# A change to a kernel

A Trainium2 kernel in raw Bass. Each change is traced through the code before it is run; then its result is given, and at the end why.

## The inputs

The reference program's inputs, by name, type and shape:

~~~text
L0_attn_x: float32 [4, 512, 128]
L0_attn_ln_g: float32 [128]
L0_attn_ln_b: float32 [128]
L0_attn_mh_g: float32 [8, 64]
L0_attn_mh_b: float32 [8, 64]
L0_attn_W_up_l: float32 [256, 128]
L0_attn_b_up_l: float32 [256]
L0_attn_W_up_r: float32 [512, 128]
L0_attn_b_up_r: float32 [512]
L0_attn_W_down: float32 [128, 512]
L0_attn_b_down: float32 [128]
L0_attn_conv_w: float32 [4]
L0_attn_conv_b: float32 []
L0_attn_W_skip: float32 [512, 256]
L0_attn_b_skip: float32 [512]
L0_attn_W_i: float32 [8, 256]
L0_attn_b_i: float32 [8]
L0_attn_W_f: float32 [8, 256]
L0_attn_b_f: float32 [8]
L0_attn_W_o: float32 [512, 256]
L0_attn_b_o: float32 [512]
L0_attn_W_q: float32 [512, 256]
L0_attn_b_q: float32 [512]
L0_attn_W_k: float32 [512, 256]
L0_attn_b_k: float32 [512]
L0_attn_W_v: float32 [512, 256]
L0_attn_b_v: float32 [512]
L0_ffn_w_router: float32 [128, 8]
L0_ffn_w1: float32 [8, 128, 512]
L0_ffn_b1: float32 [8, 512]
L0_ffn_w2: float32 [8, 512, 128]
L0_ffn_b2: float32 [8, 128]
~~~

## The kernel

This version passes the check below. Parts that the changes do not touch are left out, as marked.

~~~python
import math
from contextlib import ExitStack
import concourse.bass as bass
from concourse import mybir
F32 = mybir.dt.float32
F32R = mybir.dt.float32r
BF16 = mybir.dt.bfloat16
I32 = mybir.dt.int32
U32 = mybir.dt.uint32
ALU = mybir.AluOpType
ACT = mybir.ActivationFunctionType
AX_X = mybir.AxisListType.X
P = 128
# ... lines 14 to 16 left out
NC = 4
S = NC * P
NE = 8
F = 512
# ... lines 21 to 27 left out
H = 8
HD = 64
HID = H * HD
NP_ = H // 2
# ... lines 32 to 40 left out
CONST = {}
# ... lines 42 to 55 left out
class Steps:
    def __init__(self, eng, sem):
        self.eng, self.sem, self.base, self.n = eng, sem, 0, 0
    def did(self, ins):
        ins.then_inc(self.sem, 1)
        self.n += 1
    def do(self, ins):
        self.did(ins)
        self.eng.wait_ge(self.sem, self.base + self.n)
    def settle(self):
        self.eng.wait_ge(self.sem, self.base + self.n)
    def loop(self, i, per):
        self.before = self.base + self.n
        self.base, self.n, self.per = self.before + i * per, 0, per
# ... lines 70 to 72 left out
def macaron(nc, x, consts, colpack, rowpack, w_router, w1, w2, b2, wul, wult, wurt, wqt, wkt, wskt, wvt, wot,
# ... lines 74 to 79 left out
    with ExitStack() as ctx:
        def sb(name, shape, dt=F32):
            return ctx.enter_context(nc.sbuf_tensor(name, shape, dt))
        def sem(name):
            return ctx.enter_context(nc.semaphore(name))
        bank = [ctx.enter_context(nc.psum_tensor(f"bank{i}", [P, 512], F32)) for i in range(8)]
        with ExitStack() as first:
            def whole(name, shape):
                return first.enter_context(nc.sbuf_tensor(name, shape, F32))
# ... lines 89 to 119 left out
        WOT = sb("WOT", [P, 2, HID])
# ... lines 121 to 123 left out
        IDB = sb("IDB", [P, P], BF16)
        MASKB = sb("MASKB", [P, 512], BF16)
# ... lines 126 to 128 left out
        SELQ = sb("SELQ", [P, NC, H * P], BF16)
# ... lines 130 to 143 left out
        LNA = sb("LNA", [P, 8, NT])
# ... lines 145 to 184 left out
        M3 = sb("M3", [P, P], BF16)
# ... lines 186 to 197 left out
        MINB = sb("MINB", [P, NC, NP_])
        E1 = sb("E1", [P, NP_, P])
        QS = sb("QS", [P, NP_, P])
        KW = sb("KW", [P, 2, H, HD])
        VX = sb("VX", [P, 2, H, HD + 1])
# ... lines 203 to 210 left out
            return XN1[:, t, SLOT:SHARE] if f == 1 and t >= NT - 2 else X[:, t, :]
        SK = [HT[:, i, :, :].rearrange("p c t -> p (c t)") for i in range(2)] + [SK23[:, i, :] for i in range(2)]
        DT = WVT[:, :, :].rearrange("p i (m t) -> p i m t", t=P)
        PT = WOT[:, :, :].rearrange("p i (m t) -> p i m t", t=P)
        w1r_flat = W1R[:, :, :].rearrange("p i n -> p (i n)")
        H2 = w1r_flat[:, 0:HID].rearrange("p (h d) -> p h d", h=H)
        SQ = w1r_flat[:, HID:2 * HID].rearrange("p (h d) -> p h d", h=H)
        CS = sb("CS", [P, NP_, HD + 1])
        DN = sb("DN", [P, 2, 2, NP_])
        HS = sb("HS", [P, 4, H])
        OUT = sb("OUT", [P, HID])
        B2R = OUT[:, :].rearrange("p (j d) -> p j d", j=RING)
        OUTT = sb("OUTT", [P, FC, P])
        CREDIT = sb("CREDIT", [1, 13])
        x_loaded = [sem(f"x_loaded_{q}") for q in range(4)]
        first_loaded, consts_loaded, cols_loaded = sem("first_loaded"), sem("consts_loaded"), sem("cols_loaded")
        ffn_loaded, folds_loaded, attn_loaded = sem("ffn_loaded"), sem("folds_loaded"), sem("attn_loaded")
        router_sum, router_ready = sem("router_sum"), sem("router_ready")
        cleared, constants_cast = sem("cleared"), sem("constants_cast")
        counted, picks_ready, ones_made = sem("counted"), sem("picks_ready"), sem("ones_made")
        bif_scaled, bif_full, carry_ready = sem("bif_scaled"), sem("bif_full"), sem("carry_ready")
        fill_made = sem("fill_made")
        slots_filled = [sem(f"slots_filled_{f}") for f in range(2)]
        dve_step, pool_step = sem("dve_step"), sem("pool_step")
        def per_ffn(name):
            return [sem(f"{name}_{f}") for f in range(2)]
        def per_ffn_ring(name, n=RING):
            return [[sem(f"{name}_{f}_{i}") for i in range(n)] for f in range(2)]
        var_ready, rstd_ready, xn_ready = per_ffn("var_ready"), per_ffn("rstd_ready"), per_ffn("xn_ready")
        shift_ready = per_ffn("shift_ready")
        xt_full, xt_copied, logits_full = per_ffn("xt_full"), per_ffn("xt_copied"), per_ffn("logits_full")
        shifted, exp_ready, onehot_ready = per_ffn("shifted"), per_ffn("exp_ready"), per_ffn("onehot_ready")
        ranks_full, pos_ready, scattered = per_ffn("ranks_full"), per_ffn("pos_ready"), per_ffn("scattered")
        scattered_early, roots_ready = sem("scattered_early"), sem("roots_ready")
        x_copied, share_ready = [sem(f"x_copied_{i}") for i in range(2)], sem("share_ready")
        experts_ready = sem("experts_ready")
        eid_ready, xb_loaded = per_ffn("eid_ready"), per_ffn_ring("xb_loaded")
        xbt_full, xbt_copied, w1_copied = per_ffn("xbt_full"), per_ffn("xbt_copied"), per_ffn("w1_copied")
        idx_copied = per_ffn("idx_copied")
        h_full, relu_act, relu_dve = per_ffn("h_full"), per_ffn("relu_act"), per_ffn("relu_dve")
        y_full, y_ready, y_sent = per_ffn("y_full"), per_ffn("y_ready"), per_ffn_ring("y_sent")
        y_loaded, ffn_done = [sem(f"y_loaded_{q}") for q in range(4)], sem("ffn_done")
        folds_ready, fold_full, folds_split = sem("folds_ready"), sem("fold_full"), sem("folds_split")
        skip_bias_ready = sem("skip_bias_ready")
        attn_consts = sem("attn_consts")
        w2_loaded, w_high, w_low = sem("w2_loaded"), sem("w_high"), sem("w_low")
        xt_high, xc_high, xc_low = sem("xt_high"), sem("xc_high"), sem("xc_low")
        a_var, a_rstd, z_ready, first_z_ready = sem("a_var"), sem("a_rstd"), sem("z_ready"), sem("first_z_ready")
        z_shift_ready = sem("z_shift_ready")
        pj_full, pj_free = sem("pj_full"), [sem(f"pj_free_{i}") for i in range(2)]
        tr_full, tr_free = sem("tr_full"), sem("tr_free")
        tanh_ready, xc_ready, rows_ready = sem("tanh_ready"), sem("xc_ready"), sem("rows_ready")
        rth_ready, m3_ready = sem("rth_ready"), sem("m3_ready")
        dm_full, dm_free, st_full, pt_ready = sem("dm_full"), sem("dm_free"), sem("st_full"), sem("pt_ready")
        hv_full, hv_read, cs_ready, qs_ready = sem("hv_full"), sem("hv_read"), sem("cs_ready"), sem("qs_ready")
        cen_ready, sq_ready, hvar_ready = sem("cen_ready"), sem("sq_ready"), sem("hvar_ready")
        hn_ready, outg_ready = sem("hn_ready"), sem("outg_ready")
        cs_copied = sem("cs_copied")
        PJ = bank[0:2]
        TR, DM = bank[2], bank[3]
        SB = bank[4:6]
        NB_ = bank[6:8]
        EARLY_LOGITS, EARLY_RANKS = PJ[1], PJ[0]
        LATE_LOGITS, LATE_RANKS = bank[6], bank[7]
        PJ_USES = ["z", "x0", "x1", "v0", "o0", "gates", "r0", "q0", "q1", "q2", "q3", "k0", "k1", "k2", "k3", "s0",
                   *(f"{what}{c}" for c in range(1, NC) for what in "vors")]
        NPJ = len(PJ_USES)
        LAST_USES = [*PJ_USES, "xt0", "xt1", "xt2", "lg", "rk"]
        def pj_uses(b):
            return LAST_USES if isinstance(b, int) and b == NB - 1 else PJ_USES
        TR_USES = ["k0", "k1", "u0", "k2", "u1", "o0", "d0", "u2", "o1", "d1", "o2", "d2", "o3", "d3"]
        NTR = len(TR_USES)
        def pj_bank(use):
            return LAST_USES.index(use) % 2
        def pj_full_at(b, use):
            return pj_full, b * NPJ + pj_uses(b).index(use) + 1
        def pj_read_at(b, use):
            return pj_free[pj_bank(use)], b * (NPJ // 2) + pj_uses(b).index(use) // 2 + 2
        DM_USES = ["carry", "columns", *(f"{what}{c}" for c in range(NC) for what in ("even", "odd", "state"))]
        NDM = len(DM_USES)
        def dm_full_at(b, use):
            return dm_full, b * NDM + DM_USES.index(use) + 1
        def dm_read_at(b, use):
            return dm_free, b * NDM + DM_USES.index(use) + 2
        def tr_at(b, use):
            return b * NTR + TR_USES.index(use) + 1
        def tr_read_at(b, use):
            return tr_free, tr_at(b, use) + 1
        def tr_full_at(b, use):
            return tr_full, tr_at(b, use)
        block = ctx.enter_context(nc.Block())
        def over_blocks(eng, turn, between=None, after=()):
            for j in range(RING):
                turn(j, j, 0)
                if j < len(after):
                    after[j]()
            if between:
                between()
            with eng.Fori(1, NBLK // RING) as n:
                for j in range(RING):
                    turn(RING * n + j, j, n)
            for j in range(NBLK % RING):
                turn(NBLK // RING * RING + j, j, NBLK // RING)
        GROUPS = [[(0, NT // 2), (NT // 2, NT)], [(0, NT - 4), (NT - 4, NT)]]
        TAIL = NBLK // RING * RING
        @block.sync
        def _(sp):
            for q in range(4):
                sp.dma_start(X[:, 4 * q:4 * q + 4, :], x_v[:, 4 * q:4 * q + 4, :]).then_inc(x_loaded[q], 16)
            sp.wait_ge(fill_made, 1)
            sp.wait_ge(x_loaded[3], 16)
            sp.dma_start(slots[0].rearrange("(p k) w -> p k w", p=P), FILL).then_inc(slots_filled[0], 16)
            for dst, src in ((WULT[:, :], wult), (WURT[:, :], wurt), (WVT[:, :, :], wvt), (WOT[:, :, :], wot),
                             (WIFT[:, :, :], wift)):
                sp.dma_start(dst, src).then_inc(folds_loaded, 16)
            sp.dma_start(COLS[:, :], colpack).then_inc(cols_loaded, 16)
            sp.dma_start(BROWS[0:1, :], rowpack[0:NBROW].unsqueeze(0)).then_inc(cols_loaded, 16)
            sp.dma_start(ROWS[:, :], rowpack[NBROW:NBROW + NROW].partition_broadcast(P)).then_inc(cols_loaded, 16)
            sp.dma_start(K[:, FIRST:], consts[:, FIRST:KEPT]).then_inc(consts_loaded, 16)
            sp.dma_start(W1[:, :, :], w1).then_inc(ffn_loaded, 16)
            sp.dma_start(W2[:, :, :, :], w2).then_inc(ffn_loaded, 16)
            sp.dma_start(B2[:, :, :], b2.partition_broadcast(P)).then_inc(ffn_loaded, 16)
            for f in range(2):
                if f == 1:
                    for i in range(NFILL):
                        rows = slots[1][i * FROWS * P:(i + 1) * FROWS * P, :]
                        rows = rows.rearrange("(p k) w -> p k w", p=P)
                        for at in (0, SLOT):
                            sp.dma_start(rows[:, :, at:at + SLOT], FILL1[:, :, :]).then_inc(slots_filled[1], 16)
                    sp.wait_ge(*pj_full_at(NB - 1, "s3"))
                    sp.wait_ge(*tr_read_at(NB - 2, "d3"))
                    sp.dma_start(XN1[:, 0:EARLY, SLOT:SHARE], X[:, 0:EARLY, :]).then_inc(x_copied[0], 16)
                    sp.dma_start(W2[:, :, :, :], w2).then_inc(w2_loaded, 16)
                    sp.wait_ge(*tr_read_at(NB - 1, "d1"))
                    sp.dma_start(XN1[:, EARLY:NT - 2, SLOT:SHARE], X[:, EARLY:NT - 2, :]).then_inc(x_copied[1], 16)
                def row_of(k):
                    if f == 1:
# ... lines 348 to 381 left out
        def _(pool):
# ... lines 383 to 385 left out
            def count(at, pattern, base, per_partition):
                n = math.prod(num for _, num in pattern)
                return g.iota(IO[:, at:at + n], pattern, base=base, channel_multiplier=per_partition,
# ... lines 389 to 410 left out
            def ffn(f):
                if f == 0:
# ... lines 413 to 417 left out
                    g.memset(VX[:, :, :, :], 1.0).then_inc(cleared, 1)
# ... lines 419 to 479 left out
        def _(act):
# ... lines 481 to 494 left out
            def layer_norm(f, group):
                act.wait_ge(shift_ready[f], group + 1)
                for t in range(*GROUPS[f][group]):
# ... lines 498 to 501 left out
                    a.activation(XN[f][:, t, 0:D], x_at(f, t), ACT.Identity, scale=LNA[:, 5, t:t + 1],
                                 bias=LNA[:, 6, t:t + 1]).then_inc(xn_ready[f], 1)
            def exponentials(f, lo, hi):
                act.wait_ge(shifted[f], 2 if lo else 1)
                a.activation(EX[:, lo:hi, :], EX[:, lo:hi, :], ACT.Exp).then_inc(exp_ready[f], 1)
# ... lines 507 to 518 left out
            def ffn(f):
# ... lines 520 to 527 left out
                if f == 0:
# ... lines 529 to 533 left out
                    a.activation(IDB[:, :], ident, ACT.Copy)
                    a.activation(TRIB[:, :], const("tri"), ACT.Copy)
                    a.activation(ONESB[:, :], const("ones"), ACT.Copy)
                    a.activation(MASKB[:, :], const("mask"), ACT.Copy)
                    act.wait_ge(picks_ready, 1)
                    a.activation(SELQ[:, :, :].rearrange("p c (h s) -> p (c h) s", h=H),
# ... lines 540 to 550 left out
                def relu(k, j):
                    act.wait_ge(h_full[f], 2 * k + 1)
                    for c in range(2 + f):
                        ins = a.activation(HT[:, j % 2, c, :], bank[2 + j % 2][:, c * P:(c + 1) * P], ACT.Relu,
                                           bias=W1R[:, j % 2, F + c:F + c + 1])
# ... lines 556 to 569 left out
            def z_scaled(b):
                act.wait_ge(z_shift_ready, b)
                for j in range(4):
                    t = X[:, bass.ds(b * 4 + j, 1), 1:].rearrange("p a d -> p (a d)")
                    ins = a.activation(ZB[:, j, 1:], t, ACT.Identity, scale=LA[:, 7, j:j + 1], bias=LA[:, 8, j:j + 1])
# ... lines 575 to 577 left out
                a.activation(XTH[:, :], PJ[0][:, :], ACT.Copy).then_inc(xt_high, 1)
            def head_silu(b):
                act.wait_ge(xc_ready, b + 1)
                for j in range(2):
                    act.wait_ge(*pj_full_at(b, f"x{j}"))
                    i = pj_bank(f"x{j}")
                    a.activation(YH[:, j, :], PJ[i][:, :], ACT.Identity, scale=0.5, bias=HBX[:, j:j + 1])\
                     .then_inc(pj_free[i], 1)
                act.wait_ge(*pj_read_at(b, "x0"))
                act.wait_ge(*pj_read_at(b, "x1"))
                a.activation(TH, YH, ACT.Tanh).then_inc(tanh_ready, 1)
            def round_xc(b):
                act.wait_ge(xc_ready, b + 2)
                a.activation(XCH[:, :, :], XC[:, :, :], ACT.Copy).then_inc(xc_high, 1)
            def head_gates(b):
                act.wait_ge(*pj_full_at(b, "gates"))
                i = pj_bank("gates")
                a.activation(TIF[:, 1, :], PJ[i][:, P:2 * P], ACT.Tanh, scale=1.0 / CAP, bias=BIF[:, 1:2])
                a.activation(TIF[:, 0, :], PJ[i][:, 0:P], ACT.Tanh, scale=1.0 / CAP, bias=BIF[:, 0:1])\
                 .then_inc(pj_free[i], 1)
            def head_qk(b, m):
                use = f"q{m}" if m < 4 else f"k{m - 4}"
                act.wait_ge(*pj_full_at(b, use))
                i = pj_bank(use)
                a.activation(QKT[:, m, :], PJ[i][:, :], ACT.Identity, bias=col("bq", m)).then_inc(pj_free[i], 1)
            def head_columns(b):
                act.wait_ge(*dm_full_at(b, "columns"))
                cols = DM[:, 0:2 * P].rearrange("p (i c r) -> p i c r", i=2, c=NC)
                per_chunk = DM[:, 2 * P:2 * P + 2 * NC * NP_].rearrange("p (i c m) -> p i c m", i=2, c=NC)
                a.activation(AC[:, :, :], cols[:, 0, :, 0:H], ACT.Copy)
                a.activation(EW[:, :, :], cols[:, 1, :, 0:H], ACT.Exp)
                a.activation(MINB[:, :, :], per_chunk[:, 1], ACT.Copy)
                a.activation(DEC[:, :, :], per_chunk[:, 0], ACT.Exp).then_inc(dm_free, 1)
                act.wait_ge(*dm_read_at(b, "columns"))
            def take(b, c, what):
                act.wait_ge(*pj_full_at(b, f"{what}{c}"))
                i = pj_bank(f"{what}{c}")
                if what == "v":
                    a.activation(VX[:, c % 2, :, 0:HD], PJ[i][:, :].rearrange("p (h d) -> p h d", h=H), ACT.Copy)\
                        .then_inc(pj_free[i], 1)
                elif what == "o":
                    a.activation(OT[:, c % 2, :], PJ[i][:, :], ACT.Tanh, scale=0.5).then_inc(pj_free[i], 1)
                elif what == "r":
                    a.activation(RTH[:, :], PJ[i][:, :], ACT.Tanh, scale=0.5).then_inc(rth_ready, 1)
                else:
                    a.activation(SK[c], PJ[i][:, :], ACT.Copy).then_inc(pj_free[i], 1)
            def decays(b, c, hf):
                n = b * NC + c
                act.wait_ge(pt_ready, 2 * n + 1)
                act.wait_ge(*dm_full_at(b, f"{('even', 'odd')[hf]}{c}"))
                for m in range(4):
                    h = 2 * m + hf
                    ins = a.activation(DT[:, hf, m, :], DM[:, m * P:(m + 1) * P], ACT.Exp, bias=AC[:, c, h:h + 1])
                ins.then_inc(dm_free, 1)
            def state_decays(b, c):
                n = b * NC + c
                act.wait_ge(qs_ready, n + 1)
                act.wait_ge(*dm_full_at(b, f"state{c}"))
                for m in range(4):
                    ins = a.activation(E1[:, m, :], DM[:, m * P:(m + 1) * P], ACT.Exp, bias=MINB[:, c, m:m + 1])
                ins.then_inc(dm_free, 1)
            def first_state(b):
                act.wait_ge(*tr_read_at(b, "u0"))
                a.activation(CS[:, :, 0:HD], TR[:, 0:260].rearrange("p (m d) -> p m d", m=4)[:, :, 0:HD], ACT.Copy)\
                    .then_inc(cs_copied, 1)
            def squares(b, c):
                act.wait_ge(cen_ready, b * NC + c + 1)
                a.activation(SQ[:, :, :], H2[:, :, :], ACT.Square).then_inc(sq_ready, 1)
            def out_t(b, c):
                act.wait_ge(*tr_full_at(b, f"o{c}"))
                a.activation(OUTT[:, :, :].rearrange("p m t -> p (m t)"), TR[:, :], ACT.Copy, scale=0.5)\
                    .then_inc(tr_free, 1)
            def chunk(b, c, last):
                nxt = (b, c + 1) if c < NC - 1 else None if last else (b + 1, 0)
                if c:
                    decays(b, c, 0)
                if c == 3:
                    out_t(b, 1)
                if last and c == 3:
                    xn_channels(1, 2)
                if nxt:
                    take(*nxt, "v")
                if c == 2:
                    out_t(b, 0)
                decays(b, c, 1)
                if c:
                    squares(b, c - 1)
                if nxt:
                    take(*nxt, "o")
                state_decays(b, c)
                if c == NC - 1 and not last:
                    round_xc(b + 1)
                    head_gates(b + 1)
                if nxt:
                    take(*nxt, "r")
                if c < NC - 1:
                    take(*nxt, "s")
                elif last:
                    layer_norm(1, 0)
                if c == 0:
                    first_state(b)
                if last and c == 2:
                    xn_channels(1, 0)
                    xn_channels(1, 1)
                if c == 1 and not last:
                    z_scaled(b + 1)
                if c == 2 and not last:
                    head_in(b + 1)
                    head_silu(b + 1)
            def sequence(b, last):
                for c in range(NC):
                    chunk(b, c, last)
                if not last:
                    for m in range(3):
                        head_qk(b + 1, m)
                if not last:
                    head_qk(b + 1, 3)
                out_t(b, 2)
                squares(b, 3)
# ... lines 697 to 706 left out
            def split_weights():
# ... lines 708 to 710 left out
                for high, weights, scale in ((WQH, WQT, 1.0), (WKH, WKT, HD ** -0.5), (WSKH, WSKT, 1.0)):
# ... lines 712 to 731 left out
        def _(pe):
            t_ = nc.tensor
            def mm(o, l, r, start=True, stop=True):
                return t_.matmul(o, l, r, start=start, stop=stop, skip_group_check=True)
# ... lines 736 to 755 left out
            def logits(f, q):
# ... lines 757 to 764 left out
                for t in range(4 * q, 4 * q + 4):
                    for half in range(0, P, HD):
                        at = t % 4 * P + half
                        ins = mm(dst[half:half + HD, t * NE:(t + 1) * NE], XNT[:, q, at:at + HD], WRC[:, :])
                ins.then_inc(logits_full[f], 1)
            def early_logits(q):
                pe.wait_ge(*pj_read_at(NB - 1, f"xt{q}"))
                dst = pj_wait(NB - 1, "lg")
                for t in range(4 * q, 4 * q + 4):
                    for half in range(0, P, HD):
                        at = t % 4 * P + half
                        ins = mm(dst[half:half + HD, t * NE:(t + 1) * NE], XNT[:, q, at:at + HD], WRC[:, :])
# ... lines 777 to 796 left out
            def spin(n, at=4):
                for _ in range(n):
                    mm(bank[at][:, :], IDB[:, :], MASKB[:, :])
            def ffn(f):
                if f == 0:
                    pe.wait_ge(ones_made, 1)
                    for _ in range(11):
                        mm(bank[7][:, :], MASKB[:, 0:P], MASKB[:, :])
# ... lines 805 to 815 left out
                else:
# ... lines 817 to 831 left out
                    for i, w, bias in ((7, WVT, "bv"), (4, WOT, "bo")):
                        for j in range(2):
                            mm(bank[i][:, :], FOLD[:, j, :], w[:, j, :], j == 0, False)
                        mm(bank[i][:, :], ident[0:1, :], row(bias, HID)[0:1, :], False, True).then_inc(fold_full, 1)
# ... lines 836 to 850 left out
                def up(k, j):
# ... lines 852 to 854 left out
                    for c in range(FC):
                        at, i = (2, c) if c < first else (4, c - first)
                        ins = mm(bank[at + j % 2][:, i * P:(i + 1) * P], W1R[:, j % 2, c * P:(c + 1) * P], XBT[:, j % 2, :])
# ... lines 858 to 882 left out
            def dm_wait(b, use):
                pe.wait_ge(dm_free, b * NDM + DM_USES.index(use) + 1)
                return DM
# ... lines 886 to 900 left out
            def head_x(b):
                pe.wait_ge(xt_high, b + 1)
                for j in range(2):
                    at = slice(j * P, (j + 1) * P)
                    dst = pj_wait(b, f"x{j}")
                    mm(dst[:, :], WCH[:, at], XTH[:, :], True, False)
                    mm(dst[:, :], WCL[:, at], XTH[:, :], False, False)
                    if j == 0:
                        pe.wait_ge(*pj_read_at(b, "z"))
                    mm(dst[:, :], WCH[:, at], XTL[:, :], False, True).then_inc(pj_full, 1)
# ... lines 911 to 916 left out
                            ins = mm(dst[c * Q:(c + 1) * Q, w * P:(w + 1) * P], WIF4[:, j, w, :],
                                     XC[:, j, c * P:(c + 1) * P], j == 0, j == 1)
                ins.then_inc(pj_full, 1)
            def head_carry(b):
                pe.wait_ge(carry_ready, b + 1)
                mm(dm_wait(b, "carry")[:, 0:2 * NC], SELR[:, :], ENDS[:, :, :].rearrange("p i c -> p (i c)"))\
                    .then_inc(dm_full, 1)
            def head_qk(b, high, low, name, between=None, at_=1):
                if name == "q":
                    pe.wait_ge(xc_high, b + 1)
                for m in range(4):
                    if m == at_ and between:
                        between()
                    dst = pj_wait(b, f"{name}{m}")
                    at = slice(m * P, (m + 1) * P)
                    if name == "q" and m == 0:
                        for j in range(2):
                            mm(dst[:, :], high[:, j, at], XCH[:, j, :], j == 0, False)
                            mm(dst[:, :], low[:, j, at], XCH[:, j, :], False, False)
                        pe.wait_ge(xc_low, b + 1)
                        for j in range(2):
                            ins = mm(dst[:, :], high[:, j, at], XCL[:, j, :], False, j == 1)
                        ins.then_inc(pj_full, 1)
                        continue
                    for j in range(2):
                        ins = mm3(dst[:, :], (high[:, j, at], low[:, j, at]), (XCH[:, j, :], XCL[:, j, :]),
                                  j == 0, j == 1)
                    ins.then_inc(pj_full, 1)
            def head_columns(b):
                pe.wait_ge(rows_ready, b + 1)
                dst = dm_wait(b, "columns")
                for i in range(2):
                    t_.transpose(dst[:, i * P:(i + 1) * P], AG[:, i, :], ident)
                mm(dst[:, 2 * P:2 * P + 2 * NC * NP_], DECLQ[:, :], GM[:, :, :].rearrange("p i n -> p (i n)"))\
                    .then_inc(dm_full, 1)
            def k_tokens(b, c):
                dst = tr_wait(b, f"k{c}")
                if c == 2:
                    pe.wait_ge(cs_copied, b + 1)
                for m in range(4):
                    ins = t_.transpose(dst[:, m * P:(m + 1) * P], KT[:, m, c * P:(c + 1) * P], ident)
                ins.then_inc(tr_full, 1)
            def project(b, c, what):
                at = slice(c * P, (c + 1) * P)
                if what == "s":
                    parts = [((XCH[:, j, at], XCL[:, j, at]), (WSKH[:, j, :], WSKL[:, j, :])) for j in range(2)]
                else:
                    high, low = {"v": (WVH, WVL), "o": (WOH, WOL), "r": (WURH, WURL)}[what]
                    parts = [((XTH[:, at], XTL[:, at]), (high[:, :], low[:, :]))]
                dst = pj_wait(b, f"{what}{c}")
                if what == "s":
                    mm(dst[:, :], ONESR[:, :], SKIPB[:, :], True, False)
                for n, (x_, w_) in enumerate(parts):
                    ins = mm3(dst[:, :], x_, w_, what != "s" and n == 0, n == len(parts) - 1)
                ins.then_inc(pj_full, 1)
            def decays(b, c, hf):
                dm_wait(b, f"{('even', 'odd')[hf]}{c}")
                mm(DM[:, :], IDB[:, :], MASKB[:, :], True, False)
                for m in range(4):
                    h = 2 * m + hf
                    ins = mm(DM[:, m * P:(m + 1) * P], SELQ[:, c, h * P:(h + 1) * P], M3[:, :], False, m == 3)
                ins.then_inc(dm_full, 1)
            def state_decays(b, c):
                dm_wait(b, f"state{c}")
                for m in range(4):
                    ins = mm(DM[:, m * P:(m + 1) * P], SELQ[:, c, 2 * m * P + HD:2 * m * P + HD + P], M3[:, :])
                ins.then_inc(dm_full, 1)
            def scores(b, c):
                if c == 0:
                    pe.wait_ge(*pj_read_at(b, "k2"))
                    pe.wait_ge(*pj_read_at(b, "k3"))
                for m in range(4):
                    for hf in range(2):
                        rows = slice(hf * HD, (hf + 1) * HD)
                        ins = mm(SB[hf][:, m * P:(m + 1) * P], KT[rows, m, c * P:(c + 1) * P],
                                 QT[rows, m, c * P:(c + 1) * P])
                        if m == 3:
                            ins.then_inc(st_full, 1)
            def from_state(b, c):
                n = b * NC + c
                if c == 0:
                    pe.wait_ge(cs_ready, b + 1)
                else:
                    if c == 1:
                        pe.wait_ge(cs_copied, b + 1)
                    pe.wait_ge(*tr_read_at(b, f"u{c - 1}"))
                pe.wait_ge(hv_read, n + 1)
                pe.wait_ge(qs_ready, n + 2)
                first = HD if c == 0 else 0
                for m in range(4):
                    for hf in range(2):
                        rows = slice(hf * HD, (hf + 1) * HD)
                        for half in [slice(0, P)] if m == 0 else [slice(0, HD), slice(HD, P)]:
                            mm(NB_[hf][half, m * 65 + first:(m + 1) * 65], QS[rows, m, half], CS[rows, m, first:],
                               m == 0, False)
            def to_state(b, c):
                pe.wait_ge(*pj_read_at(b, f"v{c}"))
                assert TR_USES.index(f"u{c}") > TR_USES.index(f"k{c}")
                dst = tr_wait(b, f"u{c}")
                for h in range(H):
                    rows = slice((h % 2) * HD, (h % 2 + 1) * HD)
                    ins = mm(dst[rows, (h // 2) * 65:(h // 2 + 1) * 65], KW[:, c % 2, h, :], VX[:, c % 2, h, :])
                ins.then_inc(tr_full, 1)
            def values(b, c):
                pe.wait_ge(*pj_read_at(b, f"v{c}"))
                for hf in range(2):
                    pe.wait_ge(pt_ready, 2 * (b * NC + c) + hf + 2)
                    for m in range(4):
                        for half in (slice(0, HD), slice(HD, P)):
                            ins = mm(NB_[hf][half, m * 65:(m + 1) * 65], PT[:, hf, m, half], VX[:, c % 2, 2 * m + hf, :],
                                     False, True)
                    ins.then_inc(hv_full, 1)
            def transpose_out(b, c):
                pe.wait_ge(outg_ready, b * NC + c + 2)
                dst = tr_wait(b, f"o{c}")
                for m in range(4):
                    ins = t_.transpose(dst[:, m * P:(m + 1) * P], OUT[:, m * P:(m + 1) * P], ident)
                ins.then_inc(tr_full, 1)
            def down_out(b, c):
                dst = tr_wait(b, f"d{c}")
                for m in range(4):
                    ins = mm(dst[:, 0:D], OUTT[:, m, :], WDT[:, m, :], m == 0, m == 3)
                ins.then_inc(tr_full, 1)
            def chunk(b, c, last):
                more = c < NC - 1
                nxt = (b, c + 1) if more else None if last else (b + 1, 0)
                if c:
                    decays(b, c, 0)
                    scores(b, c)
                if c == 3:
                    transpose_out(b, 1)
                if last and c == 3:
                    xn_channels(1, 2)
                if nxt:
                    project(*nxt, "v")
                if c == 0:
                    k_tokens(b, 0)
                if c == 2:
                    transpose_out(b, 0)
                decays(b, c, 1)
                if last and c == 3:
                    early_logits(0)
                    early_logits(1)
                    state_decays(b, c)
                if c >= 2:
                    down_out(b, c - 2)
                if nxt:
                    project(*nxt, "o")
                if c < NC - 2:
                    k_tokens(b, c + 1)
                if not more and not last:
                    state_decays(b, c)
                    head_gates(b + 1)
                if last and c == 3:
                    early_logits(2)
                elif more:
                    state_decays(b, c)
                if nxt:
                    project(*nxt, "r")
                if more:
                    project(b, c + 1, "s")
                if c == 2 and not last:
                    head_z(b + 1)
                from_state(b, c)
                if more:
                    to_state(b, c)
                if last and c == 3:
                    early_ranks()
                values(b, c)
# ... lines 1086 to 1147 left out
        def _(dve):
# ... lines 1149 to 1186 left out
            def ffn(f):
                if f == 0:
                    v.memset(MASKB[:, :], 1.0).then_inc(ones_made, 1)
# ... lines 1190 to 1265 left out
            def numbers(at, n):
                v.tensor_scalar(ROWNO[:, at:at + n], ROWF[:, at:at + n], float(P), None, ALU.mult)\
                    .then_inc(eid_ready[1], 1)
                dve.wait_ge(eid_ready[1], 2 if at else 1)
            def ended(at, n, ends):
                do(v.tensor_tensor(BE[:, 0:n, :], bc(const("blk")[:, 0:n], [P, n, NE]),
                                   ends.unsqueeze(1).to_broadcast([P, n, NE]), ALU.is_ge))
                did(v.tensor_reduce(EIDF[:, at:at + n], BE[:, 0:n, :], AX_X, ALU.add))
                step.settle()
            def rows(at, n, first):
                do(v.tensor_tensor(BE[:, 0:n, :], BE[:, 0:n, :],
                                   CT[:, 9, :].unsqueeze(1).to_broadcast([P, n, NE]), ALU.mult))
                do(v.tensor_reduce(ROWF[:, at:at + n], BE[:, 0:n, :], AX_X, ALU.add))
                do(v.scalar_tensor_tensor(out=ROWF[:, at:at + n], in0=ROWF[:, at:at + n], scalar=first,
# ... lines 1280 to 1353 left out
            def blocks(f):
# ... lines 1355 to 1367 left out
                def relu(k, j):
                    dve.wait_ge(h_full[f], 2 * k + 2)
                    first = 2 + f
                    for c in range(first, FC):
                        at = (c - first) * P
                        ins = v.tensor_scalar(HT[:, j % 2, c, :], bank[4 + j % 2][:, at:at + P],
# ... lines 1374 to 1416 left out
            def gate_masks():
# ... lines 1418 to 1451 left out
                did(v.tensor_scalar(DECLQ[:, :].rearrange("p (o e) -> p o e", o=2),
                                    bc(IO[:, 16:18], [P, 2, HD]), where(15), None, ALU.is_equal))
                step.settle()
            def attn_setup():
# ... lines 1456 to 1476 left out
                did(v.tensor_scalar(COLS[:, COL["bk"]:COL["bk"] + 4], COLS[:, COL["bk"]:COL["bk"] + 4],
                                    HD ** -0.5, None, ALU.mult))
# ... lines 1479 to 1490 left out
                for i, s in enumerate((*pj_free, tr_free, xc_ready, pt_ready, dm_free, hv_read,
# ... lines 1492 to 1543 left out
            def low_weights():
# ... lines 1545 to 1547 left out
                did(v.scalar_tensor_tensor(out=WKL[:, :, :], in0=WKT[:, :, :], scalar=HD ** -0.5,
# ... lines 1549 to 1557 left out
                dve.wait_ge(xc_high, b + 1)
                dve.wait_ge(*pj_full_at(b, "gates"))
                v.tensor_tensor(XCL[:, :, :], XC[:, :, :], XCH[:, :, :].bitcast(F32), ALU.subtract).then_inc(xc_low, 1)
            def silu(b):
                dve.wait_ge(tanh_ready, b + 1)
                v.scalar_tensor_tensor(out=XC[:, :, :], in0=TH, scalar=1.0, in1=YH,
                                       op0=ALU.add, op1=ALU.mult).then_inc(xc_ready, 1)
            def reset_state():
                v.memset(CS[:, :, HD:HD + 1], 1.0).then_inc(cs_ready, 1)
            def gate_scans(b):
                dve.wait_ge(*pj_read_at(b, "gates"))
                do(v.tensor_scalar(F15[:, :], TIF[:, 1, :], CAP, None, ALU.mult))
                do(v.tensor_tensor_scan(FL[:, 0, :], const("ones"), F15[:, :], 0.0, ALU.mult, ALU.add))
                do(v.scalar_tensor_tensor(out=AG[:, 0, :], in0=TIF[:, 0, :], scalar=CAP, in1=FL[:, 0, :],
                                          op0=ALU.mult, op1=ALU.subtract))
                do(v.tensor_tensor_scan(FL[:, 1, :], AG[:, 0, :], AG[:, 0, :], NEG, ALU.max, ALU.max))
                v.tensor_tensor(ENDS[:, :, :], bc(FL[:, :, P - 1], [P, 2, NC]),
                                CMASK[:, :].unsqueeze(1).to_broadcast([P, 2, NC]), ALU.mult).then_inc(carry_ready, 1)
            def gate_rows(b):
                dve.wait_ge(*dm_full_at(b, "carry"))
                v.tensor_copy(CARRY[:, :, :].rearrange("p i c -> p (i c)"), DM[:, 0:2 * NC]).then_inc(dm_free, 1)
                dve.wait_ge(*dm_read_at(b, "carry"))
                do(v.tensor_tensor_scan(MIN[:, 1:NC + 1], CARRY[:, 1, :], CARRY[:, 0, :], 0.0, ALU.max, ALU.add))
                do(v.tensor_tensor(MINC[:, :], MIN[:, 0:NC], CMASK[:, :], ALU.mult))
                do(v.tensor_reduce(PAIR[:, 1:2], MINC[:, :], AX_X, ALU.add))
                do(v.tensor_scalar(MM[:, :], FL[:, 1, :], PAIR[:, 1:2], None, ALU.max))
                did(v.tensor_copy(MHI[:, :], MM[:, :]))
                did(v.tensor_scalar(AG[:, 1, :], AG[:, 0, :], MM[:, P - 1:P], None, ALU.subtract))
                did(v.tensor_tensor(PAIR[:, 0:1], PAIR[:, 1:2], MM[:, P - 1:P], ALU.subtract))
                step.settle()
                v.tensor_tensor(GM[:, :, :], bc(PAIR[:, :], [P, 2, NC * NP_]),
                                ROWM[:, :].unsqueeze(1).to_broadcast([P, 2, NC * NP_]), ALU.mult).then_inc(rows_ready, 1)
            def gate_copies(b):
                do(v.scalar_tensor_tensor(out=REST[:, :], in0=MHI[:, :], scalar=NMU[:, 0:1], in1=MM[:, :],
                                          op0=ALU.mult, op1=ALU.add))
                do(v.tensor_copy(MMID[:, :], REST[:, :]))
                do(v.scalar_tensor_tensor(out=REST[:, :], in0=MMID[:, :], scalar=NMU[:, 1:2], in1=REST[:, :],
                                          op0=ALU.mult, op1=ALU.add))
                v.tensor_copy(M3[:, :], REST[:, :]).then_inc(m3_ready, 1)
            def take_k(b, c):
                if c == 0:
                    dve.wait_ge(*dm_read_at(b, "columns"))
                dve.wait_ge(*tr_full_at(b, f"k{c}"))
                v.tensor_tensor(KW[:, c % 2, :, :], TR[:, :].rearrange("p (h d) -> p h d", h=H),
                                bc(EW[:, c, :], [P, H, HD]), ALU.mult).then_inc(tr_free, 1)
            def take_r(b, c):
                dve.wait_ge(rth_ready, b * NC + c + 1)
                i = pj_bank(f"r{c}")
                v.scalar_tensor_tensor(out=GR[c], in0=RTH[:, :], scalar=1.0, in1=PJ[i][:, :],
                                       op0=ALU.add, op1=ALU.mult).then_inc(pj_free[i], 1)
            def weigh(b, c, hf):
                n = b * NC + c
                dve.wait_ge(st_full, 2 * n + hf + 1)
                dve.wait_ge(*dm_read_at(b, f"{('even', 'odd')[hf]}{c}"))
                v.tensor_tensor(PT[:, hf, :, :].rearrange("p m t -> p (m t)"), SB[hf][:, :],
                                DT[:, hf, :, :].rearrange("p m t -> p (m t)"), ALU.mult).then_inc(pt_ready, 1)
            def scale_q(b, c):
                n = b * NC + c
                dve.wait_ge(*dm_read_at(b, f"state{c}"))
                v.tensor_tensor(QS[:, :, :], QT[:, :, c * P:(c + 1) * P], E1[:, :, :], ALU.mult).then_inc(qs_ready, 1)
            def new_state(b, c):
                dve.wait_ge(*tr_full_at(b, f"u{c}"))
                if c == 0:
                    dve.wait_ge(cs_ready, b + 1)
                    v.tensor_tensor(CS[:, :, HD], DEC[:, 0, :],
                                    TR[:, 0:260].rearrange("p (m d) -> p m d", m=4)[:, :, HD],
                                    ALU.add).then_inc(tr_free, 1)
                    return
                if c == 1:
                    dve.wait_ge(*tr_read_at(b, "u0"))
                    dve.wait_ge(cs_copied, b + 1)
                do(v.tensor_tensor(CS[:, :, :], CS[:, :, :], bc(DEC[:, c, :], [P, NP_, HD + 1]), ALU.mult))
                v.tensor_tensor(CS[:, :, :], CS[:, :, :], TR[:, 0:260].rearrange("p (m d) -> p m d", m=4),
                                ALU.add).then_inc(tr_free, 1)
                dve.wait_ge(*tr_read_at(b, f"u{c}"))
            def centre(b, c):
                n = b * NC + c
                sums = [NB_[hf][:, 0:260].rearrange("p (m d) -> p m d", m=4) for hf in range(2)]
                h2 = H2[:, :, :].rearrange("p (m two) d -> p two m d", two=2)
                opened = OT[:, c % 2, :].rearrange("p (m two d) -> p two m d", two=2, d=HD)
                for hf in range(2):
                    dve.wait_ge(hv_full, 2 * n + hf + 1)
                    did(v.tensor_scalar(DN[:, 0, hf, :], sums[hf][:, :, HD], 1.0, 2.0 * HEAD_EPS ** 0.5,
                                        ALU.max, ALU.mult))
                    if hf == 0:
                        step.settle()
                        dve.wait_ge(*pj_read_at(b, f"o{c}"))
                    ins = v.scalar_tensor_tensor(out=h2[:, hf], in0=opened[:, hf], scalar=1.0,
                                                 in1=sums[hf][:, :, 0:HD], op0=ALU.add, op1=ALU.mult)
                    if hf == 0:
                        did(ins)
                        step.settle()
                ins.then_inc(hv_read, 1)
                dve.wait_ge(hv_read, n + 2)
                step.settle()
                did(v.tensor_tensor(DN[:, 1, :, :], DN[:, 0, :, :], DN[:, 0, :, :], ALU.mult))
                do(v.tensor_reduce(HS[:, 0, :], H2[:, :, :], AX_X, ALU.add))
                do(v.tensor_scalar(HS[:, 0, :], HS[:, 0, :], 1.0 / HD, None, ALU.mult))
                v.tensor_tensor(H2[:, :, :], H2[:, :, :], bc(HS[:, 0, :], [P, H, HD]), ALU.subtract)\
                 .then_inc(cen_ready, 1)
            def variance(b, c):
                dve.wait_ge(sq_ready, b * NC + c + 1)
                do(v.tensor_reduce(HS[:, 1, :], SQ[:, :, :], AX_X, ALU.add))
                sums, var = (HS[:, i, :].rearrange("p (m two) -> p two m", two=2) for i in (1, 2))
                v.scalar_tensor_tensor(out=var, in0=sums, scalar=1.0 / HD, in1=DN[:, 1, :, :],
                                       op0=ALU.mult, op1=ALU.add).then_inc(hvar_ready, 1)
            def norm_products(b, c):
                dve.wait_ge(roots_ready, NC * b + c + 1)
                flat = H2[:, :, :].rearrange("p h d -> p (h d)")
                do(v.tensor_tensor(H2[:, :, :], H2[:, :, :], bc(HS[:, 3, :], [P, H, HD]), ALU.mult))
                do(v.tensor_tensor(flat, flat, row("mhg", HID), ALU.mult))
                dve.wait_ge(*pj_read_at(b, f"s{c}"))
                v.tensor_tensor(flat, flat, SK[c], ALU.add).then_inc(hn_ready, 1)
            def last_addend(b):
                dve.wait_ge(*pj_read_at(b, "r3"))
                dve.wait_ge(*pj_read_at(b, "s3"))
# ... lines 1674 to 1681 left out
            def last_products(b):
# ... lines 1683 to 1685 left out
                do(v.tensor_tensor(H2[:, :, :], H2[:, :, :], bc(HS[:, 3, :], [P, H, HD]), ALU.mult))
# ... lines 1687 to 1793 left out
def _shape_constants(np):
    k = np.zeros((P, NCONST), np.float32)
    def put(name, a):
        at, w = CONST[name]
        k[:a.shape[0], at:at + w] = a
# ... lines 1799 to 1805 left out
    put("decl", (np.arange(H)[:, None] % 2) == (np.arange(P)[None, :] >= HD))
# ... lines 1807 to 1855 left out
~~~

## The check

Each version is built for the chip and then run in the instruction-level simulator with its race detector on. The run must end, and the outputs must be finite and agree with the reference within bounds. A version can fail by a data race, a semaphore race, a deadlock, NaN or inf, wrong values, a read of memory that it has not written, or a refusal by the build. The simulator fills memory that was never written with NaN and refuses most reads of bytes that still belong to an earlier tile.

## Change 1, to the kernel above

~~~diff
--- before.py
+++ after.py
@@ -971,7 +971,9 @@
                 ins.then_inc(pj_full, 1)
             def decays(b, c, hf):
                 dm_wait(b, f"{('even', 'odd')[hf]}{c}")
-                mm(DM[:, :], IDB[:, :], MASKB[:, :], True, False)
+                for at in (slice(0, HD), slice(HD, P)):
+                    own = [AP_.rearrange("p (m t) -> p m t", t=P)[:, :, at] for AP_ in (DM[at, :], MASKB[:, :])]
+                    mm(own[0], IDB[:, at], own[1], True, False)
                 for m in range(4):
                     h = 2 * m + hf
                     ins = mm(DM[:, m * P:(m + 1) * P], SELQ[:, c, h * P:(h + 1) * P], M3[:, :], False, m == 3)
@@ -1022,9 +1024,10 @@
                 for hf in range(2):
                     pe.wait_ge(pt_ready, 2 * (b * NC + c) + hf + 2)
                     for m in range(4):
-                        for half in (slice(0, HD), slice(HD, P)):
-                            ins = mm(NB_[hf][half, m * 65:(m + 1) * 65], PT[:, hf, m, half], VX[:, c % 2, 2 * m + hf, :],
-                                     False, True)
+                        for half in (slice(HD, P), slice(0, HD)):
+                            till = half.stop
+                            ins = mm(NB_[hf][half, m * 65:(m + 1) * 65], PT[0:till, hf, m, half],
+                                     VX[0:till, c % 2, 2 * m + hf, :], False, True)
                     ins.then_inc(hv_full, 1)
             def transpose_out(b, c):
                 pe.wait_ge(outg_ready, b * NC + c + 2)
~~~

### Trace

1. The diff, hunk by hunk.
   - Hunk 1, PE `decays`: the one 128x512 mask matmul into `DM` (bank 3) becomes two. Each has stationary `IDB[:, at]` [128,64], moving `MASKB` viewed as [128,4,64], and output `DM[at]` viewed as [64,4,64], with start True and stop False.
   - Hunk 2, PE `values`: the half order becomes (64:128), (0:64). The contraction is cut to partitions `0:till` of `PT` and `VX`, so K=128 and then K=64. The outputs stay `NB_[hf]` (banks 6, 7).
   - No semaphore line or count changes.

2. Operand shapes in hunk 1. For `at`=0:64, `DM[0:64,:]` is [64,512], then p m t = [64,4,128], sliced to [64,4,64] with steps 128 and 1. The moving side is [128,4,64] and the stationary [128,64], so K=128, M=64, N=256 on both sides. For `at`=64:128 the output starts at partition 64, a legal column tile. Everything stays in one 2 KiB bank. `t=P` uses the global P, and `at` is bound in the enclosing function. The shapes agree.

3. Does the second start matmul erase the first one's written bits? The Trainium skill's PSUM page gives the zero region as the whole bank times the 32-partition quadrants written. The first call clears quadrants 0,1 and sets columns m*128+0..63 there. The second clears quadrants 2,3 only and sets columns m*128+64..127. Rows 0-63 keep their bits.

4. The following `mm(DM[:, m*P:(m+1)*P], SELQ..., M3[:, :], False, m == 3)`, with m=0:
   - rows 0-63, columns 0-63: bit set, so mask plus selection;
   - rows 0-63, columns 64-127: bit clear, so overwritten by selection alone;
   - rows 64-127, columns 0-63: overwritten, no mask;
   - rows 64-127, columns 64-127: mask added.

   The same happens for m=1 (columns 128-255) and m=3 (columns 384-511). Old contents of the bank are replaced, not added to, and every one of the 512 columns is written before ACT reads.

5. Is dropping the mask off the diagonal right? `scores` uses `KT` as stationary and `QT` as moving, so the partition is key s and the column is query t. A causal mask is neutral for s in 0-63, t in 64-127, and forbids all of s in 64-127, t in 0-63. The definition of "mask" is left out. The max scan over earlier positions in `gate_scans` fits a causal one, which makes the first quadrant's loss harmless.

6. Who reads the now unmasked quadrant s≥64, t<64? ACT writes `DT` from all of `DM`, DVE's `weigh` writes all of `PT`, and `values` reads `PT`. For half 64:128, till=128: PT[0:128, hf, m, 64:128], all keys, correct. For half 0:64, till=64: PT[0:64, hf, m, 0:64] with VX[0:64]. PT[64:128, ..., 0:64] is never read. The two hunks match.

7. Could that quadrant become inf? The exponent is a(s) minus the running max at t, with `AC` as bias. For s≤t it is at most zero, but for s>t it has no such cap: a contains minus the cumulative sum of `F15`. Overflow would need a rise of about 88 within at most 127 steps. With the gate inputs and biases unseen, this cannot be closed numerically. Moderate gates give large finite numbers, and even an inf would not enter the matmul sums of step 6. A residual risk remains if an intermediate inf is reported.

8. Accumulation in `values`. In `from_state`, m=0 starts over slice(0,P), clearing the bits of all quadrants of each bank; the rest use False. At c=0 only column m*65+64 is seeded; columns 0-63 of each m are clear, so each half's single write overwrites them. The halves lie in different quadrants, so swapping their order changes no sum.

9. Does `hv_full` still cover both halves? The increment now sits on m=3, half 0:64, K=64. The Trainium skill's TensorE page has matmuls complete in program order, so the earlier K=128 write is finished too. The counts stay one per hf, and `centre` waits 2n+hf+1 as before.

10. Row tiles. K=64 at partitions 0-63 sits at row 0; the neighbouring K=128 call writes quadrants 2,3 while this writes 0,1, so they do not share a bank × quadrant. `from_state` with hf=1 uses row tile 64 on bank 7; before any K=64 write there come all eight hf=0 value matmuls, a `pt_ready` wait and a K=128 matmul. In-order start and end then leaves no overlap.

11. Weighing: the masking removed is exactly the contraction removed, and the bits behave as the new split needs. The riskiest access is the unmasked `PT` quadrant, closed by `PT[0:till, hf, m, half]`. Only an overflow in unused values is left open, so the forecast is a pass.

Verdict before the run: it passes the check (chance of passing: 83 in 100).

### Result

The version failed with a data race.

~~~text
PsumBankConflict: PSUM bank conflict (core 0): PE WRITE(bank7) and the earlier PE WRITE(bank7) both use PSUM bank 7, partitions 0-31, and nothing orders them: the earlier instruction is PE instruction #512 and engine PE is only synchronized with PE instructions through #489. PSUM collision: two Tensor Engine matmuls from different row tiles (stationary operands at SBUF partitions 64 and 0, tiling mode 64x64) write the same PSUM bank quadrant (partitions 0-63 and 0-63) without ordering. The PE array runs different row tiles of one tiling mode concurrently; on trn2 this is NRT error 1004 (PSUM_COLLISION) at 4 or more fp32 columns per matmul and silently wrong sums at 1-2 columns.
Prior Instruction I-2703 :  PE Matmult out=[dt.float32@bank7_set+259:[[512, 64], [1, 1]]] in=[dt.float32@CS_set+16899:[[260, 64], [1, 1]], dt.float32@QS_set+33152:[[512, 64], [1, 64]]] start_tensor_calc=False stop_tensor_calc=False tile_size=(64, 64) tile_position=(64, 0) 
Current Instruction I-2735 :  PE Matmult out=[dt.float32@bank7_set:[[512, 64], [1, 65]]] in=[dt.float32@VX_set+65:[[1040, 64], [1, 65]], dt.float32@WOT_set+512:[[1024, 64], [1, 64]]] start_tensor_calc=False stop_tensor_calc=True tile_size=(64, 64) tile_position=(0, 0) 
~~~

## Trying a fix

Step 10 found this pair and wrongly let in-order completion settle it. I-2703 (#512), column 259 = 3*65+64, is `from_state` at m=3, hf=1, row tile 64; I-2735 is `values` at m=0, hf=1, row tile 0. PE is synchronized only through #489. A repair can be a completion wait between them.

~~~diff
--- before.py
+++ after.py
@@ -267,4 +267,5 @@
         hn_ready, outg_ready = sem("hn_ready"), sem("outg_ready")
         cs_copied = sem("cs_copied")
+        state_read = sem("state_read")
         PJ = bank[0:2]
         TR, DM = bank[2], bank[3]
@@ -1010,6 +1011,7 @@
                         rows = slice(hf * HD, (hf + 1) * HD)
                         for half in [slice(0, P)] if m == 0 else [slice(0, HD), slice(HD, P)]:
-                            mm(NB_[hf][half, m * 65 + first:(m + 1) * 65], QS[rows, m, half], CS[rows, m, first:],
-                               m == 0, False)
+                            ins = mm(NB_[hf][half, m * 65 + first:(m + 1) * 65], QS[rows, m, half], CS[rows, m, first:],
+                                     m == 0, False)
+                ins.then_inc(state_read, 1)
             def to_state(b, c):
                 pe.wait_ge(*pj_read_at(b, f"v{c}"))
@@ -1024,4 +1026,6 @@
                 for hf in range(2):
                     pe.wait_ge(pt_ready, 2 * (b * NC + c) + hf + 2)
+                    if hf == 1:
+                        pe.wait_ge(state_read, b * NC + c + 1)
                     for m in range(4):
                         for half in (slice(HD, P), slice(0, HD)):
~~~

The last `from_state` matmul, m=3 and hf=1, raises `state_read` once per chunk, and `values` waits for b*NC+c+1 before its first bank 7 write. The next increment follows that wait in PE order, and the next `from_state` already waits on `hv_read`. Bank 6 sees only row tile 0. One more semaphore is used. An overflow in the unmasked, unread quadrant remains the main risk, though a small one. Chance of passing: 86 in 100.

The patched version passed the check.

The run confirms that one completion wait is enough for the check; the patched version was not run on a chip. The patch cures the fault and keeps both hunks whole. Bank 6 needs no such wait, since its `from_state` rows also start at partition 0. The numbers of the try hold.

## Why change 1 failed

The Trainium skill's PSUM page decides the case: two row tiles of one tiling mode may not write one bank quadrant at the same time, in disjoint columns either, and software has to keep them apart. Before the change, `PT[:, hf, m, half]` made each `values` matmul use all 128 rows, so `from_state` met no other row tile of its mode there.

Whether a chip would collide is unclear (not run): 18 matmuls lie between the pair, many full-row.

The trace in hindsight. Step 10 went wrong. It met the right pair ("`from_state` with hf=1 uses row tile 64 on bank 7") and closed it with "In-order start and end then leaves no overlap". In-order start and end is not exclusion: matmuls of different row tiles can run together and still end in order.

The `pt_ready` wait that the step leans on is raised by DVE's `weigh`, which does not read bank 7. Putting `QS[rows, m, half]` at partition 64 beside `PT[0:till, ...]` at partition 0, both 64x64, showed the fault before the run.

The final ranking in step 11 fell with step 10. The possible overflow in step 7 was not what stopped the run, and the patched version passed with that quadrant still unmasked.

To carry over. When a change cuts a matmul's contraction to fewer partitions, compute its new row tile and tiling mode and look for an earlier or later matmul of another row tile of that mode in the same bank and quadrant; program order and a wait on another engine's unrelated work do not order the two.
